# A change to a kernel

A Trainium2 kernel in raw Bass. Each change is traced through the code before it is run; then its result is given, and at the end why.

## The inputs

The reference program's inputs, by name, type and shape:

~~~text
x: float32 [1, 256, 512]
ctx_1024: float32 [1, 25088, 512]
L0_xattn_Wq: float32 [128, 512]
L0_xattn_bq: float32 [128]
L0_xattn_Wk: float32 [128, 512]
L0_xattn_bk: float32 [128]
L0_xattn_Wv: float32 [512, 512]
L0_xattn_bv: float32 [512]
L0_attn_W_kv_down: float32 [512, 128]
L0_attn_W_k_up: float32 [128, 512]
L0_attn_W_v_up: float32 [128, 512]
L0_attn_W_q: float32 [512, 512]
L0_attn_W_q_rope: float32 [512, 32]
L0_attn_W_k_rope: float32 [128, 32]
L0_attn_W_o: float32 [512, 512]
L0_ffn_gate_w: float32 [8, 512]
L0_ffn_wg: float32 [8, 512, 128]
L0_ffn_wu: float32 [8, 512, 128]
L0_ffn_wd: float32 [8, 128, 512]
~~~

## The kernel

This version passes the check below. Parts that the changes do not touch are left out, as marked.

~~~python
from contextlib import ExitStack
import concourse.bass as bass
from concourse import mybir
ALU = mybir.AluOpType
ACT = mybir.ActivationFunctionType
F32 = mybir.dt.float32
F32R = mybir.dt.float32r
BF16 = mybir.dt.bfloat16
U32 = mybir.dt.uint32
AX_X = mybir.AxisListType.X
P = 128
T = 256
D = 512
# ... lines 14 to 16 left out
HALF = (slice(0, TILE // 2), slice(TILE // 2, TILE))
# ... lines 18 to 20 left out
class Steps:
    def __init__(self, sem, names, inc=1):
        self.sem, self.names, self.inc, self.done = sem, list(names), inc, 0
        self.value = {n: inc * (i + 1) for i, n in enumerate(self.names)}
        assert len(self.value) == len(self.names)
    def of(self, name):
        return self.sem, self.value[name]
    def mark(self, name):
        assert self.names[self.done] == name, (self.names[self.done], name)
        self.done += 1
        return self.sem, self.inc
class Named:
    pass
def half(r):
    return slice(r * P, r * P + P)
def flat(t):
    return t.rearrange("p a b -> p (a b)")
def signals(nc, ctx, NB):
    def steps(name, names, inc=1):
        return Steps(ctx.enter_context(nc.semaphore("s_" + name)), names, inc)
    s = Named()
    tiles, last = range(NB), NB - 1
    halves = [(b, k) for b in tiles for k in range(2)]
    pairs = [(p, u) for p in range(NU) for u in range(2)]
    s.dx = [steps(f"dx{r}", ["x"], 16) for r in range(2)]
    s.dwk, s.did, s.dbk, s.dwq, s.dwq2, s.dwo = (steps(n, ["w"], 16) for n in ("dwk", "did", "dbk", "dwq", "dwq2", "dwo"))
    s.dt = [steps(f"dt{k}", [b for b in tiles if b != 1], 16) for k in range(2)]
    s.dtb = [steps(f"dt{k}b", [1], 16) for k in range(2)]
    s.dn0 = steps("dn0", tiles, 16)
    s.dn1 = steps("dn1", [b for b in tiles if b != 1], 16)
    s.dn1b = steps("dn1b", [1], 16)
    s.dlate = steps("dlate", range(10), 16)
    s.dup = steps("dup", range(10), 16)
    s.dwd = [steps(f"dwd{k}", [k, k + 2], 16) for k in range(2)]
    s.dout = steps("dout", range(3), 16)
    s.wz = steps("wz", ["wz"])
    s.pz = steps("pz", ["zacc", "one"])
    s.eps = steps("eps", ["eps"])
    s.sq0 = steps("sq0", ["sq"])
    s.wkh, s.wkl = steps("wkh", ["w"]), steps("wkl", ["w"])
    s.ln = steps("ln", [(n, "first", r) for r in range(2) for n in ("stats", "aggr")] + ["eps", "rec", "mul", "add", "inv"] +
                 [(n, m) for m in range(4) for n in ("stats", "aggr", "eps", "rec", "add", "inv")])
# ... lines 63 to 70 stand in the diff
    s.kp, s.kph, s.kpl = (steps(n, tiles) for n in ("kp", "kph", "kpl"))
    s.qp, s.qph, s.qpl = (steps(n, ["q"]) for n in ("qp", "qph", "qpl"))
    s.s, s.zf = steps("s", halves), steps("zf", halves)
    s.zh, s.zl, s.za = (steps(n, tiles) for n in ("zh", "zl", "za"))
# ... lines 75 to 86 stand in the diff
    s.hqh, s.hql, s.ck, s.ckv, s.qr, s.kr, s.k, s.v = (
        steps(n, range(2)) for n in ("hqh", "hql", "ck", "ckv", "qr", "kr", "k", "v"))
    s.ve_v, s.ve_a = steps("ve_v", [0]), steps("ve_a", [1])
    s.kaa = steps("kaa", [(0, 0), (0, 1), (0, 2), (1, 0), (1, 1)])
    s.kav = steps("kav", [(0, 3), (1, 2), (1, 3)])
    s.rt = steps("rt", [(r, k) for r in range(2) for k in range(3)])
    s.ro = [steps(f"ro{r}", [(w, u) for w in range(2) for u in range(2)], 16) for r in range(2)]
    s.q = steps("q", range(4))
    s.qaa = steps("qaa", [(0, 0), (0, 2), (1, 0), (1, 2), (3, 0), (3, 1), (3, 2)])
    s.qav = steps("qav", [(0, 1), (0, 3), (1, 1), (1, 3), (2, 0), (2, 1), (2, 2), (2, 3), (3, 3)])
    s.ss, s.mx, s.tr = (steps(n, pairs) for n in ("ss", "mx", "tr"))
    s.ex = steps("ex", [(p, u, c) for p, u in pairs for c in range(4 // (UNITS[p][0] + 1))])
    s.wta = steps("wta", [(2, 0), (3, 0), (4, 0), (4, 1), (5, 0), (5, 1)])
    s.wtv = steps("wtv", [(0, 0), (0, 1), (1, 0), (1, 1), (2, 1), (3, 1)])
    s.pv = steps("pv", [0, 2, 1, 3, 4, 5])
    s.rc = steps("rc", [("inv", 0), ("wide", 0), ("inv", 1), ("wide", 1)])
    s.rr, s.rrs, s.ae, s.al, s.wo = (steps(n, range(2)) for n in ("rr", "rr_s", "ae", "al", "wo"))
    s.ah = steps("ah", [0, (1, 0), (1, 1)])
    s.lneh, s.lnel, s.lg = (steps(n, range(2)) for n in ("lne_h", "lne_l", "lg"))
    s.gt = steps("gt", [(n, r) for r in range(2) for n in ("copy", "max", "index", "float", "hot", "wide")])
# ... lines 107 to 118 left out
def program(nc, x, ctxn, ctxt, wkt, wqt, wvt, bqk, bv, kvd, kup, vup, wq, qrope, krope, wo, gate, wg, wu, wd,
# ... lines 120 to 122 left out
    with ExitStack() as ctx:
# ... lines 124 to 133 left out
        def bank(i):
            return ps[i // 2][:, 512 * (i % 2):512 * (i % 2) + 512]
# ... lines 136 to 150 left out
        id_s = sb("id_s", [P, P])
        x_s = sb("x_s", [P, 2, D])
        h_s = sb("h_s", [P, 2, D])
        yTh = once("yTh", [P, 4, T], F32R)
        hT = sb("hT", [P, 4, T])
        yTl = once("yTl", [P, 4, T], F32R)
# ... lines 157 to 163 left out
        wvh = sb("wvh", [P, 4, D], F32R)
# ... lines 165 to 167 left out
        wvl = sb("wvl", [P, 4, D], F32R)
# ... lines 169 to 186 left out
        wql = sm("wql", [P, 4, D], F32R)
# ... lines 188 to 199 left out
        wqh = once("wqh", [P, 4, D], F32R)
        hTh = sb("hTh", [P, 4, T], F32R)
        hTl = sb("hTl", [P, 4, T], F32R)
        wo_s = once("wo_s", [P, 4, D])
        wol = sb("wol", [P, 4, D], F32R)
        woh = sb("woh", [P, 4, D], F32R)
# ... lines 206 to 217 left out
        qk = sa("qk", [P, 16, T])
        qa, ka = qk[:, 0:8], qk[:, 8:16]
# ... lines 220 to 222 left out
        rtx.close()
        wT = [sa(f"wT{i}", [P, 512]) for i in range(4)]
        att.close()
        gm = [sb(f"gm{i}", [P, 512]) for i in range(2)]
        g2 = [sb(f"g2{i}", [P, 512]) for i in range(2)]
        it = sb("it", [P, 8, P])
        itc = [sb(f"itc{i}", [P, P]) for i in range(2)]
        ixw = [sb(f"ixw{i}", [P, P]) for i in range(2)]
        tih = [sb(f"tih{i}", [P, P], F32R) for i in range(2)]
        til = [sb(f"til{i}", [P, P]) for i in range(2)]
        itl = [sb(f"itl{i}", [P, 8, P], F32R) for i in range(2)]
        itp = sb("itp", [P, 2, P])
        itn = sb("itn", [P, P])
        o_s = sb("o_s", [P, 2, D])
        sb("rest", [P, 512])
        wgh = sb("wgh", [P, 4, 8, P], F32R)
        wgl = sb("wgl", [P, 4, 8, P], F32R)
        wuh = sb("wuh", [P, 4, 8, P], F32R)
        wul = sb("wul", [P, 4, 8, P], F32R)
# ... lines 242 to 247 stand in the diff
        late = [(kvd_s[:], kvd), (qr_s[:], qrope), (kr_s[:], krope), (kup_s[:], kup), (vup_s[:], vup),
                (gate_s[:], gate), (cs_s[:], cossin), (mk_s[:], mask), (io_s[:], iota), (bv_s[:], bv)]
        ups = [tuple(flat(t[:, 2 * k:2 * k + 2]) for t in (wvt, wvh, wvl)) for k in range(2)]
        ups += [tuple(flat(t[:, c]) for t in m) for m in ((wg, wgh, wgl), (wu, wuh, wul)) for c in range(4)]
        mv = st[:, 12:16].rearrange("p (r k) -> p r k", r=2)
        SB, TB = ((4, 6), (5, 7)), (0, 3)
        UB, IB = ((5, 7), (4, 0)), (6, 3)
        AB = (1, 2, 5)
        IC = (bank(3)[:, 0:P], bank(2)[:, 0:P])
        SIDES = ((2, slice(0, T)), (5, slice(T, D)))
        def stat(k, n=2):
            return st[:, k:k + n]
        def col(m, k, n=1):
            return st[:, 32 * (m % 2) + k:32 * (m % 2) + k + n]
        def raw_t(b):
            return raw1 if b == 1 else rawt
        def raw_n(b, k):
            return wst if (b, k) == (1, 1) else rawn[:, HALF[k]]
        def t_landed(b, k):
# ... lines 267 to 274 left out
        def chunks(bk):
            return bank(bk).rearrange("p (c n) -> p c n", c=4)
# ... lines 277 to 282 left out
        def _(e):
# ... lines 284 to 302 left out
            e.wait_ge(*s.lnt.of(("first", 1)))
# ... lines 304 to 332 left out
            e.dma_start(wo_s[:], wo).then_inc(*s.dwo.mark("w"))
            wdp = [flat(wd[:, 2 * k:2 * k + 2, :]) for k in range(4)]
            e.wait_ge(*s.kp.of(last))
            e.dma_start(wds[0][:], wdp[0]).then_inc(*s.dwd[0].mark(0))
            e.wait_ge(*s.av1.of("y"))
            e.dma_start(wds[1][:], wdp[1]).then_inc(*s.dwd[1].mark(1))
            for r in range(2):
                n = half(r)
                e.wait_ge(*s.rt.of((r, 2)))
                for w, part in enumerate((qa, ka)):
                    a = rt[:, 2, w, n].rearrange("p (o n) -> p o n", o=1).to_broadcast([32, 8, P])
                    for u in range(2):
                        e.dma_start(part[64 * u + 32:64 * u + 64, :, n], a).then_inc(*s.ro[r].mark((w, u)))
            for k in range(2):
                e.wait_ge(*s.wdl.of(k))
                e.dma_start(wds[k][:], wdp[k + 2]).then_inc(*s.dwd[k].mark(k + 2))
            for i, (r, cols) in enumerate(((0, slice(0, D)), (1, SIDES[0][1]), (1, SIDES[1][1]))):
                e.wait_ge(*s.o.of(i))
                e.dma_start(outr[:, r, cols], o_s[:, r, cols]).then_inc(*s.dout.mark(i))
            e.wait_ge(*s.dout.of(2))
        @block.gpsimd
        def _(e):
# ... lines 355 to 360 stand in the diff
                return e.activation(dst, src, ACT.Copy, scale=scale)
            def table(fn, c=1):
                return e.activation(sq[0:1, c:c + 1], sq[0:1, 0:1], fn)
            def split_t(b, k):
                e.wait_ge(*t_landed(b, k).of(b))
                if b == 1:
                    e.wait_ge(*s.kw.of(k))
                    e.wait_ge(*s.tl.of((0, k)))
                copy(th[:, HALF[k]], raw_t(b)[:, HALF[k]]).then_inc(*s.th.mark((b, k)))
            def split_n(b, k):
                e.wait_ge(*n_landed(b, k).of(b))
                if k == 0 and b >= 2:
                    e.wait_ge(*s.av.of(b - 2))
                if k == 1 and 1 <= b < last:
                    e.wait_ge(*s.avh.of(b - 1))
                copy(n_part(nh, th, b, k), raw_n(b, k)).then_inc(*s.nh.mark((b, k)))
            def key_part(b):
                e.wait_ge(*s.kp.of(b))
                e.activation(kph[:], bank(b % 2), ACT.Identity, bias=bqk_s[:, 1:2]).then_inc(*s.kph.mark(b))
            def weights(b):
                for g in range(2):
# ... lines 382 to 385 left out
                    gs = slice(512 * g, 512 * g + 512)
                    e.activation(zf[:, gs], bank(2 + g), ACT.Sigmoid, scale=SC).then_inc(*s.zf.mark((b, g)))
                if b == 0:
                    e.wait_ge(*s.zf.of((0, 0)))
                    copy(zh[0][:, 0:512], zf[:, 0:512]).then_inc(*s.zh0.mark("zh"))
                e.wait_ge(*s.zf.of((b, 1)))
                if b == 0:
                    copy(zh[0][:, 512:1024], zf[:, 512:1024]).then_inc(*s.zh.mark(0))
                else:
                    copy(zh[b % 2][:], zf[:]).then_inc(*s.zh.mark(b))
            def query_weights(k):
# ... lines 397 to 400 left out
                n = slice(2 * k, 2 * k + 2)
                copy(flat(wqh[:, n]), flat(wq_s[:, n]), -0.125).then_inc(*s.wqh.mark(k))
            e.dma_start(wk_s[:], wkt).then_inc(*s.dwk.mark("w"))
            e.dma_start(id_s[:], ident).then_inc(*s.did.mark("w"))
# ... lines 405 to 408 left out
            copy(wkh[:], wk_s[:]).then_inc(*s.wkh.mark("w"))
            e.wait_ge(*s.ln.of(("aggr", "first", 1)))
            e.wait_ge(*s.eps.of("eps"))
            e.activation(stat(18), mv[:, :, 1], ACT.Sqrt, bias=eps_s[:]).then_inc(*s.lnq.mark("first"))
            split_t(0, 0)
            split_t(0, 1)
            e.wait_ge(*s.lnt.of(("first", 0)))
            copy(hT[:, :, 0:P], chunks(6), 2.0).then_inc(*s.lne_a.mark("first"))
# ... lines 417 to 424 left out
            for b in range(NB - 1):
# ... lines 426 to 439 left out
                if i is not None:
                    e.wait_ge(*s.dup.of(i))
                    copy(ups[i][1], wst).then_inc(*s.uph.mark(i))
            weights(last)
            def sum_turned(step, r, c, bk):
                e.wait_ge(*s.yt.of(step))
                copy(yTh[:, c, half(r)], chunks(bk)[:, c]).then_inc(*s.yt_e.mark(step))
            def output_weights(k):
                n = slice(2 * k, 2 * k + 2)
                copy(flat(woh[:, n]), flat(wo_s[:, n])).then_inc(*s.woh.mark(k))
            def root(m):
                e.wait_ge(*s.ln.of(("aggr", m)))
                e.activation(col(m, 14), col(m, 9), ACT.Sqrt, bias=eps_s[:]).then_inc(*s.lnq.mark(m))
            def key_copies(r, bk, part):
                src = bank(bk).rearrange("p (t n) -> p t n", t=4)
                for i in part:
                    copy(ka[64 * (i % 2):64 * (i % 2) + 32, i // 2::2, half(r)],
                         src[32 * i:32 * i + 32]).then_inc(*s.kaa.mark((r, i)))
            def value_copy(r, bk):
                e.wait_ge(*s.v.of(r))
                copy(v_s[:, r, :], bank(bk)).then_inc(*s.ve_a.mark(r))
            def latent(r, bk):
                e.wait_ge(*s.ck.of(r))
                copy(ckv[:, half(r)], bank(bk)[:, 0:P]).then_inc(*s.ckv.mark(r))
            def query_copies(t, bk, part=(0, 2)):
                e.wait_ge(*s.q.of(t))
                for i in part:
                    copy(qa[64 * (i % 2):64 * (i % 2) + 32, 2 * t + i // 2, :],
                         bank(bk)[32 * i:32 * i + 32, 0:T]).then_inc(*s.qaa.mark((t, i)))
            table(ACT.Sqrt)
            e.wait_ge(*s.av0.of("y"))
            copy(y_s[:, 0, :], bank(4)).then_inc(*s.ya.mark(0))
# ... lines 472 to 495 stand in the diff
            latent(1, 5)
            key_copies(0, 4, range(1, 3))
            table(ACT.Exp)
            query_copies(0, 1)
            query_copies(1, 5)
            e.wait_ge(*s.k.of(1))
            key_copies(1, 3, range(2))
            value_copy(1, 0)
            def exps(p):
                qt, heads = UNITS[p]
                n, cs = P * (qt + 1), 4 // (qt + 1)
                for u in range(2):
                    w, k = w_s[2 * (p % 2) + u], 2 * p + u
                    e.wait_ge(*s.mx.of((p, u)))
                    if p >= 2:
                        e.wait_ge(*s.tr.of((p - 2, u)))
                    for c in range(cs):
                        h = heads[u + 2 * c]
                        e.activation(w[:, n * c:n * c + n], sbank(p, u)[:, n * c:n * c + n], ACT.Exp,
                                     bias=sm_s[:, k, 4 + c:5 + c], scale=-1.0,
                                     accum_out=esum[:, qt, h:h + 1]).then_inc(*s.ex.mark((p, u, c)))
            def weights_out(p, u):
# ... lines 518 to 520 left out
                copy(wT[2 * (p % 2) + u][:], bank(TB[u])).then_inc(*s.wta.mark((p, u)))
# ... lines 522 to 528 left out
            copy(rr, bank(0)).then_inc(*s.rrs.mark(0))
# ... lines 530 to 535 left out
            root(2)
# ... lines 537 to 540 left out
            copy(rr, bank(4)).then_inc(*s.rrs.mark(1))
            def norm_high(r, bk):
                e.wait_ge(*s.lnt.of(2 + r))
                copy(hTh[:, :, half(r)], chunks(bk), 2.0).then_inc(*s.lneh.mark(r))
            def norm_full(r, bk):
                e.wait_ge(*s.lnel.of(r))
                copy(hT[:, :, half(r)], chunks(bk), 2.0).then_inc(*s.lne_a.mark(2 + r))
            def down_high(k):
                e.wait_ge(*s.dwd[k % 2].of(k))
                copy(flat(wdh[:, 2 * k:2 * k + 2]), wds[k % 2][:]).then_inc(*s.wdh.mark(k))
            def square(r, k):
                e.wait_ge(*s.gu.of((r, k, 0)))
                e.wait_ge(*s.gt.of(("hot", r)))
                for i in range(4):
                    x_ = 4 * k + i
                    m = e.activation(gm[k][:, half(i)], bank(UB[k][0])[:, half(i)], ACT.Relu, scale=oh[:, r, x_:x_ + 1])
# ... lines 557 to 561 left out
            def turned(r):
                e.wait_ge(*s.ti.of(r))
                copy(tih[r][:], bank(IB[r])[:, 0:P]).then_inc(*s.tih.mark(r))
            norm_high(0, 6)
            norm_full(0, 6)
            root(3)
# ... lines 568 to 581 left out
        def _(e):
            def split_t(b, k):
# ... lines 584 to 588 left out
                e.tensor_tensor(tl[:, n], raw_t(b)[:, n], th[:, n], ALU.subtract).then_inc(*s.tl.mark((b, k)))
            def split_n(b, k):
# ... lines 591 to 598 left out
                e.tensor_tensor(n_part(nl, tl, b, k), raw_n(b, k), n_part(nh, th, b, k),
                                ALU.subtract).then_inc(*s.nl.mark((b, k)))
            def key_part(b):
                e.wait_ge(*s.kph.of(b))
                e.scalar_tensor_tensor(out=kpl[:], in0=bank(b % 2), scalar=bqk_s[:, 1:2], in1=kph[:],
                                       op0=ALU.add, op1=ALU.subtract).then_inc(*s.kpl.mark(b))
            def weights(b):
                e.wait_ge(*s.zh.of(b))
                e.tensor_tensor(zl[b % 2][:], zf[:], zh[b % 2][:], ALU.subtract).then_inc(*s.zl.mark(b))
# ... lines 608 to 611 left out
            def query_weights(k):
                n = slice(2 * k, 2 * k + 2)
                e.wait_ge(*s.wqh.of(k))
                e.scalar_tensor_tensor(out=flat(wql[:, n]), in0=flat(wq_s[:, n]), scalar=-0.125, in1=flat(wqh[:, n]),
                                       op0=ALU.mult, op1=ALU.subtract).then_inc(*s.wql.mark(k))
            e.memset(eps_s[:], EPS).then_inc(*s.eps.mark("eps"))
            e.memset(sq[:], 1.0).then_inc(*s.sq0.mark("sq"))
            for r in range(2):
                e.wait_ge(*s.dx[r].of("x"))
                e.bn_stats(st[:, 6 * r:6 * r + 6], x_s[:, r, :]).then_inc(*s.ln.mark(("stats", "first", r)))
                e.wait_ge(*s.ln.of(("stats", "first", r)))
                e.bn_aggr(mv[:, r, :], st[:, 6 * r:6 * r + 6]).then_inc(*s.ln.mark(("aggr", "first", r)))
            e.wait_ge(*s.ln.of(("aggr", "first", 1)))
            e.tensor_scalar(stat(16), mv[:, :, 1], EPS, None, ALU.add).then_inc(*s.ln.mark("eps"))
            e.wait_ge(*s.lnq.of("first"))
            e.reciprocal(stat(20), stat(18)).then_inc(*s.ln.mark("rec"))
            e.wait_ge(*s.ln.of("rec"))
            e.tensor_tensor(stat(22), stat(16), stat(20), ALU.mult).then_inc(*s.ln.mark("mul"))
# ... lines 630 to 634 left out
            for r in range(2):
                e.tensor_scalar(h_s[:, r, :], x_s[:, r, :], mv[:, r, 0:1], stat(26 + r, 1),
                                ALU.subtract, ALU.mult).then_inc(*s.lnh.mark(("first", r)))
            e.wait_ge(*s.wkh.of("w"))
            e.tensor_tensor(wkl[:], wk_s[:], wkh[:], ALU.subtract).then_inc(*s.wkl.mark("w"))
            split_t(0, 0)
            e.wait_ge(*s.lnt.of(("first", 1)))
            e.tensor_scalar(hT[:, :, P:T], chunks(7), 2.0, None, ALU.mult).then_inc(*s.lne_v.mark("first"))
# ... lines 643 to 645 left out
            e.scalar_tensor_tensor(out=qpl[:], in0=bank(6)[:, 0:T], scalar=bqk_s[:, 0:1], in1=qph[:],
                                   op0=ALU.add, op1=ALU.subtract).then_inc(*s.qpl.mark("q"))
            key_part(0)
            split_t(1, 1)
            split_n(0, 0)
            for b in range(NB - 1):
                weights(b)
                if b == 0:
                    split_n(0, 1)
                weight_sum(b)
                key_part(b + 1)
                if b + 2 < NB:
                    split_t(b + 2, 0)
                    split_t(b + 2, 1)
                split_n(b + 1, 0)
                split_n(b + 1, 1)
                if b >= NB - 3:
                    query_weights(b - (NB - 3))
                i = up_turn(b)
                if i is not None:
                    e.wait_ge(*s.uph.of(i))
                    e.tensor_tensor(ups[i][2], wst, ups[i][1], ALU.subtract).then_inc(*s.upl.mark(i))
            weights(last)
            weight_sum(last)
# ... lines 670 to 686 stand in the diff
                e.tensor_tensor(flat(wol[:, n]), flat(wo_s[:, n]), flat(woh[:, n]), ALU.subtract).then_inc(*s.wol.mark(k))
            def norm_stats(m, bk):
                r = m % 2
                e.tensor_tensor(x1[:, r, :], bank(bk), x1[:, r, :], ALU.add).then_inc(*s.x1.mark(m))
                e.wait_ge(*s.x1.of(m))
                e.bn_stats(col(m, 0, 6), x1[:, r, :]).then_inc(*s.ln.mark(("stats", m)))
                e.wait_ge(*s.ln.of(("stats", m)))
                e.bn_aggr(col(m, 8, 2), col(m, 0, 6)).then_inc(*s.ln.mark(("aggr", m)))
                e.wait_ge(*s.ln.of(("aggr", m)))
                e.tensor_scalar(col(m, 12), col(m, 9), EPS, None, ALU.add).then_inc(*s.ln.mark(("eps", m)))
            def norm_rows(m):
                r = m % 2
                e.wait_ge(*s.lnq.of(m))
                e.reciprocal(col(m, 16), col(m, 14)).then_inc(*s.ln.mark(("rec", m)))
                e.wait_ge(*s.ln.of(("rec", m)))
                e.scalar_tensor_tensor(out=col(m, 18), in0=col(m, 12), scalar=col(m, 16), in1=col(m, 14),
                                       op0=ALU.mult, op1=ALU.add).then_inc(*s.ln.mark(("add", m)))
                e.wait_ge(*s.ln.of(("add", m)))
                e.reciprocal(col(m, 20), col(m, 18)).then_inc(*s.ln.mark(("inv", m)))
                e.wait_ge(*s.ln.of(("inv", m)))
                e.tensor_scalar(h_s[:, r, :], x1[:, r, :], col(m, 8), col(m, 20),
                                ALU.subtract, ALU.mult).then_inc(*s.lnh.mark(m))
            def query_low(r):
                e.wait_ge(*s.hqh.of(r))
                e.tensor_tensor(hql[:, :, half(r)], hT[:, :, half(r)], hqh[:, :, half(r)],
                                ALU.subtract).then_inc(*s.hql.mark(r))
            def rope(r, bk):
                n = half(r)
# ... lines 715 to 717 left out
                for k in range(2):
                    a = bank(bk)[32 * k:32 * k + 32, 0:T].rearrange("p (w n) -> p w n", w=2)
                    e.tensor_tensor(rt[:, k, :, n], a, cs2[32 * k:32 * k + 32, :, n],
                                    ALU.mult).then_inc(*s.rt.mark((r, k)))
                e.wait_ge(*s.rt.of((r, 1)))
                e.tensor_tensor(rt[:, 2, :, n], rt[:, 0, :, n], rt[:, 1, :, n], ALU.add).then_inc(*s.rt.mark((r, 2)))
            def key_copies(r, bk, part):
                e.wait_ge(*s.k.of(r))
                src = bank(bk).rearrange("p (t n) -> p t n", t=4)
                for i in part:
                    e.tensor_copy(ka[64 * (i % 2):64 * (i % 2) + 32, i // 2::2, half(r)],
                                  src[32 * i:32 * i + 32]).then_inc(*s.kav.mark((r, i)))
            def value_copy(r, bk):
                e.wait_ge(*s.v.of(r))
                e.tensor_copy(v_s[:, r, :], bank(bk)).then_inc(*s.ve_v.mark(r))
            def query_copies(t, bk, part=(1, 3)):
                e.wait_ge(*s.q.of(t))
                for i in part:
                    e.tensor_copy(qa[64 * (i % 2):64 * (i % 2) + 32, 2 * t + i // 2, :],
                                  bank(bk)[32 * i:32 * i + 32, 0:T]).then_inc(*s.qav.mark((t, i)))
            sum_turned(0)
            e.wait_ge(*s.zs1.of("z"))
            e.tensor_copy(zcol[:], bank(0)[:, 0:2]).then_inc(*s.zr.mark("z"))
            e.wait_ge(*s.zr.of("z"))
            e.wait_ge(*s.dlate.of(9))
            for r in range(2):
                e.scalar_tensor_tensor(out=x_s[:, r, :], in0=bv_s[:], scalar=zcol[:, r:r + 1], in1=x_s[:, r, :],
                                       op0=ALU.mult, op1=ALU.add).then_inc(*s.xb.mark(r))
            output_weights(0)
            e.wait_ge(*s.xp.of(0))
# ... lines 748 to 764 stand in the diff
            value_copy(0, 6)
            query_copies(0, 1)
            query_copies(1, 5)
            key_copies(1, 3, range(2, 4))
            def maxima(p):
                c = 4 // (UNITS[p][0] + 1)
                for u in range(2):
                    e.wait_ge(*s.ss.of((p, u)))
                    e.tensor_reduce(sm_s[:, 2 * p + u, 4:4 + c], sbank(p, u).rearrange("p (c n) -> p c n", c=c),
                                    AX_X, ALU.min).then_inc(*s.mx.mark((p, u)))
            def weights_out(p, u):
                e.wait_ge(*s.tr.of((p, u)))
                if p >= 2:
                    e.wait_ge(*s.pv.of(p - 2))
                e.tensor_copy(wT[2 * (p % 2) + u][:], bank(TB[u])).then_inc(*s.wtv.mark((p, u)))
            def sums(qt):
                p = max(p for p in range(NU) if UNITS[p][0] == qt)
                e.wait_ge(*s.ex.of((p, 1, 3 if qt == 0 else 1)))
                e.reciprocal(einv[:, qt, :], esum[:, qt, :]).then_inc(*s.rc.mark(("inv", qt)))
# ... lines 784 to 786 left out
            src = [chunks(bk) for bk in AB]
            parts = (slice(0, 3), slice(3, 4))
            r4 = rr[:].rearrange("p (t n) -> p t n", t=4)
            def out_high(qt):
                e.wait_ge(*s.rrs.of(qt))
                if qt == 0:
                    e.wait_ge(*s.pv.of(2))
                    e.tensor_tensor(aTh[:, :, half(0)], src[0], r4, ALU.mult).then_inc(*s.ah.mark(0))
                else:
                    for w, c in enumerate(parts):
                        e.wait_ge(*s.pv.of(4 + w))
                        e.tensor_tensor(aTh[:, c, half(1)], src[1 + w][:, c], r4[:, c], ALU.mult).then_inc(*s.ah.mark((1, w)))
            def out_low(qt):
                n = half(qt)
                if qt:
                    e.tensor_tensor(aT[:, parts[0], n], src[1][:, parts[0]], r4[:, parts[0]], ALU.mult)
                    e.tensor_tensor(aT[:, parts[1], n], src[2][:, parts[1]], r4[:, parts[1]], ALU.mult).then_inc(*s.ae.mark(1))
                else:
                    e.tensor_tensor(aT[:, :, n], src[0], r4, ALU.mult).then_inc(*s.ae.mark(0))
                e.wait_ge(*s.ae.of(qt))
                e.tensor_tensor(aTl[:, :, n], aT[:, :, n], aTh[:, :, n], ALU.subtract).then_inc(*s.al.mark(qt))
# ... lines 808 to 830 left out
            def norm_low(r, bk):
                n = half(r)
                e.wait_ge(*s.lneh.of(r))
                e.scalar_tensor_tensor(out=hTl[:, :, n], in0=chunks(bk), scalar=2.0, in1=hTh[:, :, n],
                                       op0=ALU.mult, op1=ALU.subtract).then_inc(*s.lnel.mark(r))
            def down_low(k):
                n = slice(2 * k, 2 * k + 2)
                e.wait_ge(*s.wdh.of(k))
                e.tensor_tensor(flat(wdl[:, n]), wds[k % 2][:], flat(wdh[:, n]), ALU.subtract).then_inc(*s.wdl.mark(k))
            def route(r, bk):
                e.wait_ge(*s.lg.of(r))
                e.tensor_copy(lg[:, r, :], bank(bk)[:, 0:8]).then_inc(*s.gt.mark(("copy", r)))
                e.wait_ge(*s.gt.of(("copy", r)))
# ... lines 844 to 851 left out
            def inter(r, k):
# ... lines 853 to 856 left out
                e.tensor_tensor(flat(it[:, 4 * k:4 * k + 4]), bank(UB[k][1]), g2[k][:], ALU.mult).then_inc(*s.it.mark((r, k)))
# ... lines 858 to 874 left out
            def turned(r):
                e.wait_ge(*s.tih.of(r))
                e.tensor_tensor(til[r][:], bank(IB[r])[:, 0:P], tih[r][:], ALU.subtract).then_inc(*s.til.mark(r))
            def dealt(r, g):
                w = slice(2 * g, 2 * g + 2)
# ... lines 880 to 882 left out
                for o, a, step in ((ith, tih, s.ith), (itl, til, s.itl)):
                    a = a[r][:].rearrange("p (o n) -> p o n", o=1).to_broadcast([P, 2, P])
                    e.tensor_tensor(o[r][:, w, :], hot[r][:, w, :], a, ALU.mult).then_inc(*step.mark((r, g)))
# ... lines 886 to 915 left out
            result(0, 0, 0, bank(1), slice(0, D))
# ... lines 917 to 919 left out
            for i, (b, cols) in enumerate(SIDES):
                result(1 + i, 1, (1, i), bank(b)[:, 0:T], cols)
        @block.tensor
        def _(e):
            def mm(o, w, x, start, stop):
                return e.matmul(o, w, x, start=start, stop=stop)
            KEYS = [(wkh, th), (wkl, th), (wkh, tl)]
            def key(b, i, c):
                w, t = KEYS[i]
                return mm(bank(b % 2), w[:, c * P:(c + 1) * P], t[:, c * 512:(c + 1) * 512],
# ... lines 930 to 937 left out
            def score(b, i, j):
                k, w = [(kph, qph), (kph, qpl), (kpl, qph)][i]
                return mm(bank(2 + j // 2)[:, T * (j % 2):T * (j % 2) + T], k[:, j * P:(j + 1) * P], w[:],
# ... lines 941 to 951 left out
            def value(b, j, r, i):
                z, parts, spare = [(zh, nh, th), (zl, nh, th), (zh, nl, tl)][i]
                n = n_part(parts, spare, b, j // 2)[:, (j % 2) * D:(j % 2) * D + D]
                return mm(bank(4 + r), z[b % 2][:, j * T + r * P:j * T + r * P + P], n,
# ... lines 956 to 1005 left out
            def transposes(src, r, bk):
                for k in range(4):
                    m = e.transpose(bank(bk)[:, k * P:(k + 1) * P], src[:, r, k * P:(k + 1) * P], id_s[:])
                return m
            e.wait_ge(*s.wz.of("wz"))
            for _ in range(17):
                mm(bank(7), wz[:, 0:P], wz[:], True, True)
            e.wait_ge(*s.did.of("w"))
            for r in range(2):
                e.wait_ge(*s.lnh.of(("first", r)))
                transposes(h_s, r, 6 + r).then_inc(*s.lnt.mark(("first", r)))
# ... lines 1017 to 1029 left out
            e.wait_ge(*s.lne_a.of("first"))
            e.wait_ge(*s.lne_v.of("first"))
            e.wait_ge(*s.dwq.of("w"))
            for c in range(4):
                m = mm(bank(6)[:, 0:T], wq0[:, c * P:(c + 1) * P], hT[:, c, :], c == 0, c == 3)
# ... lines 1035 to 1049 left out
                        m.then_inc(*s.s.mark((0, j // 2)))
            e.wait_ge(*s.th.of((1, 1)))
            for i, c in ((0, 2), (0, 3), (1, 2), (1, 3)):
                key(1, i, c)
            e.wait_ge(*s.tl.of((1, 0)))
            key(1, 2, 0)
            key(1, 2, 1)
            e.wait_ge(*s.tl.of((1, 1)))
            key(1, 2, 2)
            key(1, 2, 3).then_inc(*s.kp.mark(1))
            values(0)
            for b in range(1, NB - 1):
                scores(b)
                keys(b + 1)
                if b < NB - 2:
                    values(b)
            row_values(last - 1, 0, (2, 3), True)
            scores(last)
            row_values(last - 1, 1, (2,), False)
            last_values(0).then_inc(*s.av0.mark("y"))
# ... lines 1070 to 1082 stand in the diff
                return m
            def latents(r, b_c, b_q):
                n = half(r)
                project(bank(b_c)[:, 0:P], kvd_s, n).then_inc(*s.ck.mark(r))
                e.wait_ge(*s.x1.of(r))
                project(bank(b_q)[:, 0:P], qr_s, n).then_inc(*s.qr.mark(r))
                e.wait_ge(*s.ckv.of(r))
                mm(bank(b_q)[:, P:T], kr_s[:], ckv[:, n], True, True).then_inc(*s.kr.mark(r))
            def keys_up(r, b_k):
                n = half(r)
                for t in range(4):
                    m = mm(bank(b_k)[:, P * t:P * t + P], kup_s[:, P * t:P * t + P], ckv[:, n], t == 0, t == 3)
                m.then_inc(*s.k.mark(r))
            def values_up(r, b_v, k):
                w = slice(T * k, T * k + T)
                return mm(bank(b_v)[:, w], ckv[:, half(r)], vup_s[:, w], k == 0, k == 1)
            def query(t, bk):
                n = half(t)
                for i, (w, h) in enumerate(((wqh, hqh), (wql, hqh), (wqh, hql))):
                    if t == 0:
                        for step in ((s.hqh, s.wqh), (s.wql,), (s.hql,))[i]:
                            e.wait_ge(*step.of(1))
                    for c in range(4):
                        m = mm(bank(bk)[:, 0:T], w[:, c, n], h[:, c, :], (i, c) == (0, 0), (i, c) == (2, 3))
                m.then_inc(*s.q.mark(t))
            e.wait_ge(*s.ya.of(0))
            transposes(y_s, 0, 6).then_inc(*s.yt.mark(0))
            value(last, 0, 1, 2)
            value(last, 0, 1, 1)
            e.wait_ge(*s.zs.of("z"))
            e.wait_ge(*s.pz.of("one"))
            for r in range(2):
                m = mm(bank(0)[:, r:r + 1], zsum[:, half(r)], one_s[:], True, True)
            m.then_inc(*s.zs1.mark("z"))
# ... lines 1117 to 1140 stand in the diff
            e.wait_ge(*s.lnh.of(1))
            for k in range(4):
# ... lines 1143 to 1150 stand in the diff
            keys_up(1, 3)
            values_up(1, 0, 0)
            values_up(1, 0, 1).then_inc(*s.v.mark(1))
            def head_scores(p):
                qt, heads = UNITS[p]
                n = P * (qt + 1)
                for i, h in enumerate(heads):
                    u, k = h % 2, i // 2
                    rows = slice(64 * u, 64 * u + 64)
                    mm(sbank(p, u)[:, n * k:n * k + n], qa[rows, h // 2, half(qt)], ka[rows, h // 2, 0:n],
                       i < 2, False)
                c = 512 // n
                for u in range(2):
                    o = sbank(p, u).rearrange("p (c n) -> p c n", c=c)[:, :, n - P:n]
                    mm(o, mk_s[:, 1, :], mk_s[:, 0:1, :].to_broadcast([P, c, P]), False, True).then_inc(*s.ss.mark((p, u)))
            def weights_turn(p):
                for u in range(2):
                    e.wait_ge(*s.ex.of((p, u, 4 // (UNITS[p][0] + 1) - 1)))
                    if p:
                        e.wait_ge(*weights_t(p - 1, u))
                    for c in range(4):
                        m = e.transpose(bank(TB[u])[:, c * P:c * P + P], w_s[2 * (p % 2) + u][:, c * P:c * P + P], id_s[:])
                    m.then_inc(*s.tr.mark((p, u)))
            def head_values(p):
                qt, heads = UNITS[p]
                for kt in range(qt + 1):
                    for i, h in enumerate(heads):
# ... lines 1178 to 1180 left out
                        m = mm(bank(o)[d:d + 32, t * P:t * P + P], v_s[:, kt, 32 * h:32 * h + 32],
# ... lines 1182 to 1184 left out
            def sums_spread(qt, bk):
                e.wait_ge(*s.rc.of(("wide", qt)))
                for t in range(4):
                    m = e.transpose(bank(bk)[:, P * t:P * t + P], eexp[:, 4 * t:4 * t + 4, :].rearrange("p h o -> p (h o)"),
                                    id_s[:])
                m.then_inc(*s.rr.mark(qt))
            def project_o(r, bk):
                n = half(r)
                e.wait_ge(*s.ah.of((1, 0) if r else 0))
                for i, (t, w) in enumerate(((aTh, woh), (aTh, wol), (aTl, woh))):
                    if i == 2:
                        e.wait_ge(*s.al.of(r))
                    for c in range(4):
                        if r and (i, c) == (0, 3):
                            e.wait_ge(*s.ah.of((1, 1)))
                        m = mm(bank(bk), t[:, c, n], w[:, c, :], (i, c) == (0, 0), (i, c) == (2, 3))
# ... lines 1201 to 1212 left out
            e.wait_ge(*s.kaa.of((1, 1)))
            e.wait_ge(*s.kav.of((1, 3)))
            head_scores(1)
            e.wait_ge(*s.ve_a.of(1))
            weights_turn(0)
            e.wait_ge(*s.qaa.of((3, 2)))
            e.wait_ge(*s.qav.of((3, 3)))
            head_scores(2)
            weights_turn(1)
            head_values(0)
            head_scores(3)
            weights_turn(2)
            head_scores(4)
            e.wait_ge(*weights_t(2, 0))
            sums_spread(0, 0)
            e.wait_ge(*weights_t(2, 1))
            head_values(2)
            head_values(1)
            e.wait_ge(*s.ex.of((3, 1, 1)))
# ... lines 1232 to 1238 stand in the diff
            head_values(3)
            weights_turn(5)
            sums_spread(1, 4)
            head_values(4)
            e.wait_ge(*weights_t(5, 1))
            head_values(5)
            def logits(r, bk):
                e.wait_ge(*s.lne_a.of(2 + r))
                for c in range(4):
                    m = mm(bank(bk)[:, 0:8], hT[:, c, half(r)], gate_s[:, c, :], c == 0, c == 3)
                m.then_inc(*s.lg.mark(r))
            def turn_index(r):
                e.wait_ge(*s.gt.of(("wide", r)))
                e.transpose(IC[r], ixw[r][:], id_s[:]).then_inc(*s.tx.mark(r))
            def turn(r):
                e.wait_ge(*s.fold.of((r, 1)))
                e.transpose(bank(IB[r])[:, 0:P], itc[r][:], id_s[:]).then_inc(*s.ti.mark(r))
            def experts_up(r, k, j):
                wh, wl = ((wgh, wgl), (wuh, wul))[j]
                n = 0
                for c in range(4):
                    for w, h in ((wh, hTh), (wl, hTh), (wh, hTl)):
                        n += 1
                        m = mm(bank(UB[k][j]), h[:, c, half(r)], flat(w[:, c, 4 * k:4 * k + 4, :]), n == 1, n == 12)
                m.then_inc(*s.gu.mark((r, k, j)))
            def down(r, o, experts, cols, wait_weights=False):
                for x_ in experts:
# ... lines 1266 to 1270 left out
                    for j, (t, w) in enumerate(((ith, wdh), (ith, wdl), (itl, wdh))):
                        m = mm(o, t[r][:, x_, :], w[:, x_, cols], (x_, j) == (experts[0], 0) and not (r == 0 and x_),
# ... lines 1273 to 1276 left out
            transposes(h_s, 0, 6).then_inc(*s.lnt.mark(2))
# ... lines 1278 to 1286 left out
            transposes(h_s, 1, 2).then_inc(*s.lnt.mark(3))
# ... lines 1288 to 1303 left out
            down(0, bank(1), range(4), slice(0, D), True)
            turn(1)
            down(0, bank(1), range(4, 8), slice(0, D), True).then_inc(*s.wd.mark(0))
            down(1, bank(7), range(6), slice(0, D)).then_inc(*s.wd.mark((1, "wide")))
            for i, (b, cols) in enumerate(SIDES):
# ... lines 1309 to 1363 left out
~~~

## The check

Each version is built for the chip and then run in the instruction-level simulator with its race detector on. The run must end, and the outputs must be finite and agree with the reference within bounds. A version can fail by a data race, a semaphore race, a deadlock, NaN or inf, wrong values, a read of memory that it has not written, or a refusal by the build. The simulator fills memory that was never written with NaN and refuses most reads of bytes that still belong to an earlier tile.

## Change 1, to the kernel above

~~~diff
--- before.py
+++ after.py
@@ -63,8 +63,8 @@
     s.lnq = steps("lnq", ["first", 0, 1, 2, 3])
     s.lnh = steps("lnh", [("first", 0), ("first", 1), 0, 1, 2, 3])
     s.lnt = steps("lnt", [("first", 0), ("first", 1), 0, (1, 0), (1, 1), (1, 2), (1, 3), 2, 3])
-    s.lne_a = steps("lne_a", ["first", 1, 2, 3])
-    s.lne_v = steps("lne_v", ["first", 0, 1])
+    s.lne_a = steps("lne_a", ["first", 0, (1, 0), (1, 1), 2, 3])
+    s.lne_v = steps("lne_v", ["first", 0])
     s.th, s.tl, s.nh, s.nl = (steps(n, halves) for n in ("th", "tl", "nh", "nl"))
     s.kw = steps("kw", range(2))
     s.kl = steps("kl", ["kl"])
@@ -75,12 +75,15 @@
     s.zh0 = steps("zh0", ["zh"])
     s.av, s.avh = (steps(n, range(NB - 2)) for n in ("av", "avh"))
     s.uph, s.upl = (steps(n, range(10)) for n in ("uph", "upl"))
-    s.wqh, s.wql, s.woh, s.wol = (steps(n, range(2)) for n in ("wqh", "wql", "woh", "wol"))
+    s.wqh, s.wql, s.woh = (steps(n, range(2)) for n in ("wqh", "wql", "woh"))
+    s.wol, s.wol_p = steps("wol", [0]), steps("wol_p", [1])
     s.zs, s.zs1, s.zr = (steps(n, ["z"]) for n in ("zs", "zs1", "zr"))
     s.xb = steps("xb", range(2))
     s.av0, s.av1 = steps("av0", ["y"]), steps("av1", ["y"])
     s.ya = steps("ya", [0, (1, 0), (1, 1)])
-    s.yt, s.yt_e, s.yt_l = (steps(n, [0, (1, 0), (1, 1)]) for n in ("yt", "yt_e", "yt_l"))
+    s.yt, s.yt_e = (steps(n, [0, (1, 0), (1, 1)]) for n in ("yt", "yt_e"))
+    s.yt_l, s.yt_p = steps("yt_l", [0]), steps("yt_p", [(1, 0), (1, 1)])
+    s.yt_f = steps("yt_f", [(1, 0), (1, 1)])
     s.xp = steps("xp", range(2))
     s.x1 = steps("x1", range(4))
     s.cs = steps("cs", range(2))
@@ -242,6 +245,7 @@
         wq0 = zf
         wst = flat(h_s[:])
         x1, y_s = x_s, h_s
+        yTf = qk[:, 0:2, :].rearrange("p a (b n) -> p (a b) n", b=2)
         xr = x.rearrange("a (r p) d -> p (a r) d", p=P)
         outr = out.rearrange("a (r p) d -> p (a r) d", p=P)
         ctn = ctxn.rearrange("(b p j) d -> b p (j d)", p=P, j=4)
@@ -355,6 +359,15 @@
             e.memset(wz[:], 0.0).then_inc(*s.wz.mark("wz"))
             e.memset(zacc[:], 0.0).then_inc(*s.pz.mark("zacc"))
             e.memset(one_s[:], 1.0).then_inc(*s.pz.mark("one"))
+            for w in range(2):
+                c = slice(2 * w, 2 * w + 2)
+                e.wait_ge(*s.yt_f.of((1, w)))
+                e.wait_ge(*s.yt_e.of((1, w)))
+                e.tensor_tensor(yTl[:, c, half(1)], yTf[:, c], yTh[:, c, half(1)],
+                                ALU.subtract).then_inc(*s.yt_p.mark((1, w)))
+            e.wait_ge(*s.woh.of(1))
+            n = slice(2, 4)
+            e.tensor_tensor(flat(wol[:, n]), flat(wo_s[:, n]), flat(woh[:, n]), ALU.subtract).then_inc(*s.wol_p.mark(1))
         @block.scalar
         def _(e):
             def copy(dst, src, scale=1.0):
@@ -472,24 +485,31 @@
             sum_turned(0, 0, slice(0, 4), 6)
             e.wait_ge(*s.dwo.of("w"))
             output_weights(0)
-            root(0)
             e.wait_ge(*s.av1.of("y"))
             for w, cols in enumerate((slice(0, T), slice(T, D))):
                 copy(y_s[:, 1, cols], bank(5)[:, cols]).then_inc(*s.ya.mark((1, w)))
             for w in range(2):
                 sum_turned((1, w), 1, slice(2 * w, 2 * w + 2), (7, 4)[w])
-            output_weights(1)
+            for w in range(2):
+                c = slice(2 * w, 2 * w + 2)
+                copy(yTf[:, c], chunks((7, 4)[w])[:, c]).then_inc(*s.yt_f.mark((1, w)))
+            root(0)
             e.wait_ge(*s.dlate.of(9))
             for w, f in enumerate((-0.125, 1.0)):
                 copy(cs2[:, w, :], cs_s[:], f).then_inc(*s.cs.mark(w))
+            output_weights(1)
+            e.wait_ge(*s.lnt.of(0))
+            copy(hT[:, 2:4, half(0)], chunks(0)[:, 2:4], 2.0).then_inc(*s.lne_a.mark(0))
             e.wait_ge(*s.lne_v.of(0))
+            e.wait_ge(*s.lne_a.of(0))
             copy(hqh[:, :, half(0)], hT[:, :, half(0)]).then_inc(*s.hqh.mark(0))
             latent(0, 1)
             root(1)
-            e.wait_ge(*s.lnt.of((1, 3)))
-            copy(hT[:, 2:4, half(1)], chunks(7)[:, 2:4], 2.0).then_inc(*s.lne_a.mark(1))
-            e.wait_ge(*s.lne_v.of(1))
-            e.wait_ge(*s.lne_a.of(1))
+            for w in range(2):
+                c = slice(2 * w, 2 * w + 2)
+                e.wait_ge(*s.lnt.of((1, 2 * w + 1)))
+                copy(hT[:, c, half(1)], chunks((0, 7)[w])[:, c], 2.0).then_inc(*s.lne_a.mark((1, w)))
+            e.wait_ge(*s.lne_a.of((1, 1)))
             copy(hqh[:, :, half(1)], hT[:, :, half(1)]).then_inc(*s.hqh.mark(1))
             e.wait_ge(*s.k.of(0))
             key_copies(0, 4, range(1))
@@ -670,17 +690,9 @@
             e.wait_ge(*s.za.of(last))
             e.tensor_reduce(zsum[:], zacc[:].rearrange("p (j n) -> p n j", j=4), AX_X, ALU.add).then_inc(*s.zs.mark("z"))
             def sum_turned(r):
-                if r == 0:
-                    e.wait_ge(*s.yt_e.of(0))
-                    e.wait_ge(*s.zs.of("z"))
-                    e.tensor_tensor(yTl[:, :, half(r)], chunks(6), yTh[:, :, half(r)],
-                                    ALU.subtract).then_inc(*s.yt_l.mark(0))
-                else:
-                    for w in range(2):
-                        c = slice(2 * w, 2 * w + 2)
-                        e.wait_ge(*s.yt_e.of((1, w)))
-                        e.tensor_tensor(yTl[:, c, half(r)], chunks((7, 4)[w])[:, c], yTh[:, c, half(r)],
-                                        ALU.subtract).then_inc(*s.yt_l.mark((1, w)))
+                e.wait_ge(*s.yt_e.of(r))
+                e.wait_ge(*s.zs.of("z"))
+                e.tensor_tensor(yTl[:, :, half(r)], chunks(6), yTh[:, :, half(r)], ALU.subtract).then_inc(*s.yt_l.mark(r))
             def output_weights(k):
                 n = slice(2 * k, 2 * k + 2)
                 e.wait_ge(*s.woh.of(k))
@@ -748,17 +760,13 @@
             e.wait_ge(*s.xb.of(1))
             norm_stats(0, 2)
             norm_rows(0)
-            sum_turned(1)
             e.wait_ge(*s.lnt.of(0))
-            e.tensor_scalar(hT[:, :, half(0)], chunks(0), 2.0, None, ALU.mult).then_inc(*s.lne_v.mark(0))
-            output_weights(1)
-            query_low(0)
+            e.tensor_scalar(hT[:, 0:2, half(0)], chunks(0)[:, 0:2], 2.0, None, ALU.mult).then_inc(*s.lne_v.mark(0))
             e.wait_ge(*s.xp.of(1))
             norm_stats(1, 3)
             norm_rows(1)
-            e.wait_ge(*s.lnt.of((1, 1)))
-            e.tensor_scalar(hT[:, 0:2, half(1)], chunks(0)[:, 0:2], 2.0, None, ALU.mult).then_inc(*s.lne_v.mark(1))
             rope(0, 2)
+            query_low(0)
             query_low(1)
             key_copies(0, 4, range(3, 4))
             rope(1, 7)
@@ -1070,13 +1078,17 @@
             for i in range(3):
                 value(last - 1, 3, 1, i)
             value(last, 0, 1, 0)
-            def project_v(r, bk):
-                for i, (t, w) in enumerate(((yTh, wvh), (yTh, wvl), (yTl, wvh))):
-                    for c in range(4):
-                        if i != 1 and c % 2 == 0:
-                            e.wait_ge(*(s.yt_l if i else s.yt_e).of((1, c // 2) if r else 0))
-                        m = mm(bank(bk), t[:, c, half(r)], w[:, c, :], (i, c) == (0, 0), (i, c) == (2, 3))
-                m.then_inc(*s.xp.mark(r))
+            def project_v(r, bk, part):
+                for n in part:
+                    i, c = n // 4, n % 4
+                    t, w = ((yTh, wvh), (yTh, wvl), (yTl, wvh))[i]
+                    if i == 0 and c % 2 == 0:
+                        e.wait_ge(*s.yt_e.of((1, c // 2) if r else 0))
+                    if i == 2 and c % 2 == 0:
+                        e.wait_ge(*(s.yt_p.of((1, c // 2)) if r else s.yt_l.of(0)))
+                    m = mm(bank(bk), t[:, c, half(r)], w[:, c, :], n == 0, n == 11)
+                if n == 11:
+                    m.then_inc(*s.xp.mark(r))
             def project(o, w, n):
                 for c in range(4):
                     m = mm(o, w[:, c, :], hT[:, c, n], c == 0, c == 3)
@@ -1117,24 +1129,27 @@
             e.wait_ge(*s.upl.of(1))
             e.wait_ge(*s.zf.of((last, 1)))
             value(last, 1, 1, 0)
-            project_v(0, 2)
+            project_v(0, 2, range(8))
             value(last, 1, 1, 1)
             value(last, 1, 1, 2)
             for j in (2, 3):
                 for i in range(3):
                     m = value(last, j, 1, i)
             m.then_inc(*s.av1.mark("y"))
+            project_v(0, 2, range(8, 12))
             for k in range(4):
                 if k % 2 == 0:
                     e.wait_ge(*s.ya.of((1, k // 2)))
                 m = e.transpose(bank(7 if k < 2 else 4)[:, k * P:(k + 1) * P], y_s[:, 1, k * P:(k + 1) * P], id_s[:])
                 if k % 2:
                     m.then_inc(*s.yt.mark((1, k // 2)))
+            project_v(1, 3, range(11))
             e.wait_ge(*s.lnh.of(0))
             e.wait_ge(*s.zr.of("z"))
             transposes(h_s, 0, 0).then_inc(*s.lnt.mark(0))
-            project_v(1, 3)
+            project_v(1, 3, range(11, 12))
             e.wait_ge(*s.lne_v.of(0))
+            e.wait_ge(*s.lne_a.of(0))
             latents(0, 1, 2)
             keys_up(0, 4)
             values_up(0, 6, 0)
@@ -1143,8 +1158,7 @@
                 e.transpose(bank(0 if k < 2 else 7)[:, k * P:(k + 1) * P], h_s[:, 1, k * P:(k + 1) * P],
                             id_s[:]).then_inc(*s.lnt.mark((1, k)))
             values_up(0, 6, 1).then_inc(*s.v.mark(0))
-            e.wait_ge(*s.lne_v.of(1))
-            e.wait_ge(*s.lne_a.of(1))
+            e.wait_ge(*s.lne_a.of((1, 1)))
             latents(1, 5, 7)
             query(0, 1)
             query(1, 5)
@@ -1232,7 +1246,8 @@
             head_scores(5)
             e.wait_ge(*s.rrs.of(0))
             weights_turn(3)
-            e.wait_ge(*s.wol.of(1))
+            e.wait_ge(*s.wol.of(0))
+            e.wait_ge(*s.wol_p.of(1))
             e.wait_ge(*s.ex.of((4, 1, 1)))
             project_o(0, 6)
             weights_turn(4)
~~~

### Trace

1. Hunks in order.
 - Semaphores: `lne_a` becomes "first", 0, (1,0), (1,1), 2, 3 and `lne_v` becomes "first", 0. `wol` keeps 0, and `wol_p` takes 1. `yt_l` keeps 0, and `yt_p` and `yt_f` take (1,0) and (1,1).
 - `yTf`: an F32 view of `qk[:, 0:2, :]`, shape [128, 4, 128].
 - GpSimd: two subtracts into `yTl` and one into `wol`.
 - Scalar: `root(0)` and `output_weights(1)` move. New copies go from banks 7 and 4 into `yTf`, and from bank 0 into `hT[:, 2:4, half(0)]`. Row 1 of `hT` comes wholly from Scalar.
 - Vector: loses row 1 of `sum_turned`, `output_weights(1)`, half of the row-0 `hT` copy and all of the row-1 one. `query_low(0)` moves after `rope(0, 2)`.
 - Tensor: `project_v` takes a `part`. Banks 2 and 3 accumulate in pieces, and the waits are renamed.

2. Mark order. Scalar marks `lne_a` "first", 0, (1,0), (1,1), then 2 and 3 in `norm_full`. `yt_e` marks 0, (1,0), (1,1), and `yt_f` marks (1,0), (1,1). Vector marks `lne_v` "first" then 0, and `wol` 0. GpSimd marks `yt_p` twice and `wol_p` once. Every list matches, and each semaphore has one incrementing engine. Any use of the old names in omitted lines is not visible.

3. Shape and legality of `yTf`. `qk` slices to [128, 2, 256], and `b=2` gives [128, 4, 128]; `yTf[:, c]` is [128, 2, 128], equal to `yTh[:, c, half(1)]`. All GpSimd operands (`yTf`, `yTh`, `yTl`, `wo_s`, `woh`, `wol`) are SBUF, so the rule against PSUM on that engine is respected. Scalar does the PSUM reading.

4. Does anything overwrite `yTf` before GpSimd reads it? Scalar writes it and marks `yt_f`; GpSimd waits for `yt_f` and `yt_e`. The next writers of `qa[:, 0:2]` are `query_copies(0, 1)`, after `s.q.of(0)`, and the `ro` DMAs, after `rt`. Both need Tensor work issued after `project_v(1, 3, ...)`, whose n=8 and n=10 wait `yt_p` (1,0) and (1,1). The WAR is closed. What `qk` overlaid earlier is in omitted allocation lines.

5. Banks 7 and 4. The `yTf` copies read bank 7 chunks 0:2 and bank 4 chunks 2:4. The next Tensor writes there are the row-1 `h_s` transposes (bank 7, k=2) and `keys_up(0, 4)`. Both come after n=10 waited `yt_p.of((1, 1))`, which implies both `yt_f` increments, so the readers have finished.

6. `project_v` in pieces. Row 0 runs n=0..7, then values into bank 5, then n=8..11 with start at n=0 and stop at n=11. Bank 2 gets no other start in between. Row 1 runs n=0..10, then transposes into bank 0, then n=11 in bank 3. Each accumulation stays alone in its bank, and `xp` is marked only when the last `n` is 11.

7. Deadlock? `xp(0)` needs `yt_l(0)`, from Vector's `sum_turned(0)`, which needs Scalar's `yt_e(0)` and `zs`. Vector then does `norm_stats(0)`. Scalar reaches `root(0)` after `av1`, `ya`, `yt_e` and `yt_f`, none of which needs `lnq(0)`. GpSimd gets `yt_f`, so n=8..10 proceed. `lnh(0)` follows `root(0)`, then `lnt(0)`, then n=11 and `xp(1)`. `root(1)` comes after `latent(0, 1)`, whose `ck(0)` needs only `lne_v(0)` and `lne_a(0)`. No cycle appears.

8. Row 0 of `hT`, bank 0. Tensor runs `transposes(h_s, 0, 0).then_inc(*s.lnt.mark(0))`. Two engines now wait for that one increment:
 - Scalar: `e.wait_ge(*s.lnt.of(0))`, then `copy(hT[:, 2:4, half(0)], chunks(0)[:, 2:4], 2.0)`.
 - Vector: `e.wait_ge(*s.lnt.of(0))`, then `e.tensor_scalar(hT[:, 0:2, half(0)], chunks(0)[:, 0:2], ...)`.
 Does anything order them? Scalar's `e.wait_ge(*s.lne_v.of(0))` comes after its own copy and protects only `hqh`. Vector waits on no `lne_a`. Earlier Scalar work is `output_weights(1)` and earlier Vector work is `norm_rows(0)`; neither ties to the other's read. So both reads can start together when `lnt` reaches 3.

9. Is disjointness enough? The columns differ: 0:256 for Vector, 256:512 for Scalar. But both lie in bank 0, on all 128 partitions, thus in all four quadrants. The Trainium skill's page "PSUM — Partial Sum Buffer" states that a ScalarE read with a VectorE read of one bank and quadrant raises `PSUM_COLLISION`, disjoint columns included, and that colliding readers mostly get wrong data. This pair is an unordered bank conflict.

10. Is the printed code elsewhere free of such pairs? Row 1 formerly split chunks 0:2 (bank 0, Vector) from 2:4 (bank 7, Scalar), in different banks. `key_copies(0, 4, ...)` shares bank 4, but `src[32 * i:32 * i + 32]` gives each copy its own quadrant. `norm_high`, `norm_low` and `norm_full` chain through `lneh` and `lnel`. The new row-0 pair has neither a separate bank, nor a separate quadrant, nor a wait.

11. Remaining places. Row 1 on Scalar reads bank 0 after `lnt` (1,1) while Tensor writes bank 7, so there is no clash. Tensor writes bank 0 again only after `lne_v(0)` and `lne_a(0)`. `query_low(0)` waits `hqh(0)`, which follows both halves. `project_o` waits `wol.of(0)` and `wol_p.of(1)`, which together cover `wol`.

12. Weighing. Deadlock, marks, shapes and the `yTf` lifetime close on the printed lines, apart from what `qk` overlays. The one open fault is Scalar and Vector reading bank 0 unordered after `lnt(0)`. The race detector should report this bank conflict, unless it ignores read against read. The forecast is a data race.

Verdict before the run: it fails with a data race (chance of passing: 14 in 100).

### Result

The version failed with a data race.

~~~text
PsumBankConflict: PSUM bank conflict (core 0): Activation READ(ps0) and the earlier DVE READ(ps0) both use PSUM bank 0, partitions 0-31, and nothing orders them: the earlier instruction is DVE instruction #386 and engine Activation is only synchronized with DVE instructions through #385.
Prior Instruction I-3034 : DVE TensorScalarPtr wait:S[s_lnt]>=3 out=[dt.float32@hT_set:[[1024, 128], [256, 2], [1, 128]]] in=[dt.float32@ps0_set:[[1024, 128], [1, 256]], 2] op0=AluOpType.mult reverse0=False op1=AluOpType.bypass reverse1=False apply_transpose=False is_tensor_scalar_addr=False is_scalar_tensor_tensor=False is_tensor_tensor_scan=False negate_second_output=False  update:S[s_lne_v]++1
Current Instruction I-1749 : ACT Activation wait:S[s_lnt]>=3 out=[dt.float32@hT_set+512:[[1024, 128], [256, 2], [1, 128]]] in=[dt.float32@ps0_set+256:[[1024, 128], [1, 256]], 0, 2, 0] func=ActivationFunctionType.Copy  update:S[s_lne_a]++1
~~~

## Trying a fix

Step 8 found this. DVE #386 is Vector's `tensor_scalar` into `hT[:, 0:2, half(0)]`; Activation's I-1749 is Scalar's copy at offset 256. Both wait only `s_lnt>=3`, both read bank 0, and Scalar is synchronized through DVE #385. Scalar must wait `lne_v.of(0)` before its copy.

~~~diff
--- before.py
+++ after.py
@@ -500,6 +500,6 @@
             output_weights(1)
             e.wait_ge(*s.lnt.of(0))
+            e.wait_ge(*s.lne_v.of(0))
             copy(hT[:, 2:4, half(0)], chunks(0)[:, 2:4], 2.0).then_inc(*s.lne_a.mark(0))
-            e.wait_ge(*s.lne_v.of(0))
             e.wait_ge(*s.lne_a.of(0))
             copy(hqh[:, :, half(0)], hT[:, :, half(0)]).then_inc(*s.hqh.mark(0))
~~~

The moved wait makes Vector's read of bank 0 finish before Scalar's starts, and it still precedes the `hqh` copy. Vector's read needs `lnt(0)` and `norm_rows(0)`, whose `root(0)` Scalar has already issued, so no cycle arises. No count or space changes. The printed row-1 reads stay clear of Vector. The remaining risk is a second fault in what `qk` overlays or in omitted lines that the first stop hid. Chance of passing: 86 in 100.

The patched version passed the check.

The run confirms that the moved wait closes the bank 0 conflict and that no second fault or deadlock shows in the simulator; the patched version was not run on a chip. It cures the fault and keeps the split of the copy, but gives up the overlap of the two reads. "Scalar must wait" is too strong: a Vector wait for `lne_a.of(0)` before its own read, or separate banks for the halves, would order or part them too.

## Why change 1 failed

The deciding rule is in the message and in the Trainium skill's page "PSUM — Partial Sum Buffer": two engines may not use one bank and quadrant at once, reads and disjoint columns included. Before the change Vector alone read all of `chunks(0)`, so no second reader existed. By that page the fault is real on a chip too: an overlap raises `PSUM_COLLISION`, and colliding readers mostly get wrong data.

The trace in hindsight. Steps 8 and 9 decided it, and both hold. Step 12's doubt, "unless it ignores read against read", is settled: the detector reports read against read. Steps 2 and 4 left old names and the earlier overlay of `qk` to omitted lines. The patched version keeps both, and its pass shows no fault there in the simulator. The no-cycle finding of step 7 also fits that pass, with the added wait included.

To carry over. When a change splits the evacuation of one PSUM tile between Scalar and Vector, check that the two halves lie in different banks or quadrants, or that one read waits for the other; disjoint columns and a shared producer wait are not enough.
